# A change to a kernel

A Trainium2 kernel in Tile. Each change is traced through the code before it is run; then its result is given, and at the end why.

## The inputs

The reference program's inputs, by name, type and shape:

~~~text
x: float32 [8, 100, 512]
ctx_1024: float32 [8, 722, 512]
L0_attn_Wi: float32 [512, 512]
L0_attn_bi: float32 [512]
L0_attn_Wg: float32 [512, 512]
L0_attn_bg: float32 [512]
L0_attn_Wo: float32 [512, 512]
L0_attn_bo: float32 [512]
L0_xattn_gamma_media: float32 [512]
L0_xattn_beta_media: float32 [512]
L0_xattn_gamma_lat: float32 [512]
L0_xattn_beta_lat: float32 [512]
L0_xattn_Wq: float32 [512, 1024]
L0_xattn_bq: float32 [1024]
L0_xattn_Wkv: float32 [512, 2048]
L0_xattn_bkv: float32 [2048]
L0_xattn_Wo: float32 [1024, 512]
L0_xattn_bo: float32 [512]
L0_ffn_Wr: float32 [512, 8]
L0_ffn_br: float32 [8]
L0_ffn_W1: float32 [8, 512, 2048]
L0_ffn_W2: float32 [8, 2048, 512]
~~~

## The kernel

This version passes the check below. Parts that the changes do not touch are left out, as marked.

~~~python
from contextlib import ExitStack
import concourse.bass as bass
import concourse.tile as tile
from concourse import mybir
from concourse.masks import make_identity
from concourse._compat import with_exitstack
F32 = mybir.dt.float32
FR = mybir.dt.float32r
F16 = mybir.dt.float16
I32 = mybir.dt.int32
U32 = mybir.dt.uint32
AF = mybir.ActivationFunctionType
ALU = mybir.AluOpType
AX = mybir.AxisListType
PSUM = bass.MemoryType.PSUM
DRAM = bass.MemoryType.DRAM
P = 128
B, TQ, D = 8, 100, 512
NT = B * TQ
KD = D // P
M = 722
S = M + TQ
NKT = 7
H, DH = 8, 128
INNER = H * DH
NE, FF = 8, 2048
EPS = 1e-5
# ... lines 28 to 33 stand in the diff
        self.tc, self.nc, self.io = tc, tc.nc, io
        nc = tc.nc
        self.const = ctx.enter_context(tc.tile_pool(name="const", bufs=1))
        self.dram = ctx.enter_context(tc.tile_pool(name="scratch", bufs=1, space=DRAM))
        self.ps = ctx.enter_context(tc.tile_pool(name="ps", bufs=2, space=PSUM))
        self.small = ctx.enter_context(tc.tile_pool(name="small", bufs=4))
        self.ident = self.const.tile([P, P], F32, name="ident")
        make_identity(nc, self.ident)
        self.nw = 0
        self.mhalf = self.const.tile([P, 8], F32, name="mhalf")
        nc.gpsimd.memset(self.mhalf, -0.5)
    def pools(self, st):
        return lambda n, bufs, side="left": st.enter_context(
            self.tc.tile_pool(name=n, bufs=bufs, side=side, reuse_waits="tile"))
    def big(self, name):
        return self.ps.tile([P, 2, 512], F32, tag="big", name=name)
    def acc(self, name):
        return self.ps.tile([P, 512], F32, tag="acc", name=name)
    def tr(self, name):
        return self.ps.tile([P, 4, P], F32, tag="tr", name=name)
    def split(self, hi, lo, src):
        self.nc.scalar.copy(hi, src)
        self.nc.vector.tensor_tensor(lo, src, hi.bitcast(F32), ALU.subtract)
    def mm3(self, out, pairs):
        n = len(pairs)
        for i, ((ah, al), (bh, bl)) in enumerate(pairs):
            self.nc.tensor.matmul(out, al, bh, start=(i == 0), stop=False)
            self.nc.tensor.matmul(out, ah, bl, start=False, stop=False)
            self.nc.tensor.matmul(out, ah, bh, start=False, stop=(i == n - 1))
    def rows_bcast(self, pool, src, n, parts, name):
        t = pool.tile([parts, n], F32, name=name)
        self.nc.sync.dma_start(t, src.rearrange("(o n) -> o n", o=1).to_broadcast([parts, n]))
        return t
    def rstd(self, out, var, n, parts):
        self.nc.vector.tensor_scalar(out, var, EPS, None, ALU.add)
        self.nc.gpsimd.tensor_tensor(out, out, self.mhalf[:parts, :n], ALU.pow)
    def stats(self, mv, src, parts):
        st = self.small.tile([P, 6], F32, tag="st", name="st")
        self.nc.vector.bn_stats(st[:parts], src)
        self.nc.vector.bn_aggr(mv, st[:parts])
    def norm(self, out, src, parts, act=False):
        mv = self.small.tile([P, 2], F32, tag="mv", name="mv")[:parts]
        r = self.small.tile([P, 1], F32, tag="r", name="r")[:parts]
        self.stats(mv, src, parts)
        self.rstd(r, mv[:, 1:2], 1, parts)
        if act:
            self.nc.vector.scalar_tensor_tensor(mv[:, 0:1], mv[:, 0:1], -1.0, r, ALU.mult, ALU.mult)
# ... lines 81 to 83 left out
    def norm_affine(self, out, src, g, b, parts):
        mv = self.small.tile([P, 2], F32, tag="mv", name="mv")[:parts]
# ... lines 86 to 95 left out
    def weight(self, raws, splits, src, name):
        i = self.nw
        self.nw += 1
        raw = raws[i % len(raws)].tile([P, 4, 512], F32, tag="wraw", name=name + "_raw")
        self.nc.sync.dma_start(raw, src)
        sp = splits[i % len(splits)]
        hi = sp.tile([P, 4, 512], FR, tag="whi", name=name + "_hi")
        lo = sp.tile([P, 4, 512], FR, tag="wlo", name=name + "_lo")
        self.split(hi, lo, raw)
        return hi, lo
    def phase_ab(self, cst):
        nc, tc, io = self.nc, self.tc, self.io
        self.x1d = self.dram.tile([B, TQ, D], F32, name="x1d")
# ... lines 109 to 111 left out
        with ExitStack() as st:
            pool = self.pools(st)
            one, t2, wp = pool("ab1", 1), pool("abt", 3), pool("abw", 3)
# ... lines 115 to 121 left out
            def piece(w, et, name):
                raw = wp.tile([P, KD, 256], F32, tag="wraw", name=name + "_raw")
# ... lines 124 to 128 left out
            def weight(src, name):
                hi = wp.tile([P, 4, 512], FR, tag="whi", name=name + "_hi")
                lo = wp.tile([P, 4, 512], FR, tag="wlo", name=name + "_lo")
                for i in range(2):
                    raw = wp.tile([P, 2, 512], F32, tag="wraw", name=f"{name}_raw{i}")
                    k = slice(2 * i, 2 * i + 2)
                    nc.sync.dma_start(raw, src[:, k, :])
                    self.split(hi[:, k, :], lo[:, k, :], raw)
                return hi, lo
# ... lines 138 to 149 left out
            xs = [load_x(0), load_x(1)]
# ... lines 151 to 157 left out
            xs = [load_x(2), load_x(3)]
            wo = weight(io["WoT"].rearrange("(k p) e -> p k e", p=P), "wo")
# ... lines 160 to 187 left out
                x = a2.tile([TQ, D], F32, tag="xr", name=f"xr{b}")
# ... lines 189 to 198 left out
            def latents2(b, y):
                c = slice(b * TQ, (b + 1) * TQ)
                self.transpose_split(lnT[0][:, :, c], lnT[1][:, :, c], y, TQ, f"lnp{b}")
                t0 = a2.tile([TQ, D], FR, tag="ln0", bufs=1, name=f"ln0_{b}")
# ... lines 203 to 214 left out
            def q_heads(hp, hf):
                if hf == 0:
                    qTs[hp] = [t2.tile([P, 2, NT], FR, tag=f"h{i}", name=f"qT{i}_{hp}") for i in range(2)]
# ... lines 218 to 227 left out
            def q_keys(hp, hf):
                c = slice(hf * 400, hf * 400 + 400)
                w, q = wqk[hp // 2][1], qTs[hp]
                for dt in range(KD):
# ... lines 232 to 241 left out
                    for j in range(2):
                        eng = nc.scalar.copy if j else nc.vector.tensor_copy
# ... lines 244 to 251 left out
            ys = {}
# ... lines 253 to 296 left out
    def media(self, cst):
        pool = self.pools(cst)
        self.rawp, self.xta = pool("craw", 8, "right"), pool("cxta", 1, "right")
        self.raws, self.xts = {}, {}
    def load_rows(self, b):
        for kt in range(6):
            n = min(P, M - kt * P)
            self.raws[b, kt] = self.rawp.tile([P, D], F32, tag="raw", name=f"raw{b}_{kt}")
            self.nc.sync.dma_start(self.raws[b, kt][:n], self.io["ctx"][b, kt * P:kt * P + n, :])
    def load_latents(self, b):
        self.xts[b] = [(self.xtb if b % 2 else self.xta).tile([P, KD, S], FR, tag=f"xt{i}", name=f"xt{i}_{b}") for i in range(2)]
# ... lines 308 to 310 left out
        self.load_latents(b)
        self.load_rows(b)
    def media_norm(self, b, kt):
        n = min(P, M - kt * P)
        x = self.raws[b, kt][:n]
        self.norm_affine(x, x, self.gm[:n], self.bm[:n], n)
    def media_turn(self, b, kt):
        n = min(P, M - kt * P)
        c = slice(kt * P, kt * P + n)
        self.transpose_split(self.xts[b][0][:, :, c], self.xts[b][1][:, :, c], self.raws[b, kt][:n], n, f"xp{b}_{kt}")
    def prep(self, b, kt):
        self.media_norm(b, kt)
# ... lines 323 to 329 stand in the diff
            self.xtb, qp, two, xnp, one = pool("cxtb", 1), pool("cq", 2), pool("c2", 2), pool("cxn", 9), pool("c1", 1)
            self.init_slots(one)
            groups = [(0, (128, 128)), (256, (128, 128)), (512, (128, 128, 32))]
            raws, xts, xns = self.raws, self.xts, {}
            def keys(b, kt):
                if kt == 6:
                    n = S - 6 * P
                    t = xnp.tile([P, D], FR, tag="x6", bufs=2, name=f"x6_{b}")
                    nc.gpsimd.memset(t[32:64].bitcast(F32), 0.0)
                    for i in range(2):
                        nc.sync.dma_start(t[64 * i:64 * i + n].bitcast(F32), self.lnd[i, b, 6 * P - M:])
                    xns[b, kt] = t
                    return
                t = [xnp.tile([P, D], FR, tag=f"xn{i}", name=f"xn{i}_{b}_{kt}") for i in range(2)]
                xns[b, kt] = t
                n = min(P, M - kt * P)
                nc.scalar.copy(t[0][:n], raws[b, kt][:n])
# ... lines 347 to 349 left out
            def keys_low(b, kt):
                if kt < 6:
                    n = min(P, M - kt * P)
                    t = xns[b, kt]
                    nc.vector.tensor_tensor(t[1][:n], raws.pop((b, kt))[:n], t[0][:n].bitcast(F32), ALU.subtract)
            def queries(u):
                b, (r0, rows) = u // 3, groups[u % 3]
                n = sum(rows)
                raw = qp.tile([P, KD, 288], F32, tag="qraw", bufs=2, name=f"qraw{u}")
                nc.sync.dma_start(raw[:, :, :n], self.qpd[b // 4][:, :, b % 4, r0:r0 + n])
                t = qp.tile([P, KD, 576], FR, tag="q", name=f"q_{u}")
                nc.scalar.copy(t[:, :, :n], raw[:, :, :n])
                nc.vector.tensor_tensor(t[:, :, 320:], raw[:, :, :256], t[:, :, :256].bitcast(F32), ALU.subtract)
                if n > 256:
                    nc.vector.tensor_tensor(t[:, :, 288:320], raw[:, :, 256:], t[:, :, 256:288].bitcast(F32), ALU.subtract)
                return t
            class Rows:
                def __init__(me, u, j, at):
                    me.u, me.j, me.at, me.n = u, j, at, groups[u % 3][1][j]
                    me.c = slice(j * P, j * P + me.n)
                def products(me):
                    u, j, n, q, xt = me.u, me.j, me.n, qs[me.u], xts[me.u // 3]
                    sp = self.big(f"s{u}_{j}")
                    for i, (k0, k1) in enumerate(((0, 512), (512, S))):
                        o = sp[:n, i, :k1 - k0]
                        if n == P:
                            self.mm3(o, [((q[:, k, j * P:j * P + P], q[:, k, 320 + j * P:320 + j * P + P]), (xt[0][:, k, k0:k1], xt[1][:, k, k0:k1])) for k in range(KD)])
# ... lines 377 to 393 left out
                def max(me):
                    n = me.n
                    me.mx = self.small.tile([P, 1], F32, tag="mx", name="mx")[:n]
                    me.sm = self.small.tile([P, 1], F32, tag="sm", name="sm")[:n]
                    nc.vector.tensor_reduce(me.mx, me.s[:n], AX.X, ALU.max)
                    nc.vector.tensor_scalar(me.mx, me.mx, -SCALE, None, ALU.mult)
                def exp(me):
                    nc.scalar.activation(me.a[:me.n, :S], me.s[:me.n], AF.Exp, bias=me.mx, scale=SCALE, accum_out=me.sm)
# ... lines 402 to 406 left out
                def turn(me):
                    n = me.n
                    me.t = {}
                    for k0, k1 in ((0, 4), (4, 7)) if n == P else ((0, 7),):
                        t = self.tr(f"at{me.u}_{me.j}_{k0}")
                        if n < P:
                            t = t.rearrange("p k n -> p (k n)")[:, :NKT * n].rearrange("p (k n) -> p k n", n=n)
                        for k in range(k0, k1):
                            nc.tensor.transpose(t[:, k - k0, :n], me.a[:n, k * P:(k + 1) * P], self.ident[:n, :n])
                        me.t[k0] = t[:, :k1 - k0, :n]
                def high(me, k0, k1):
                    nc.scalar.copy(me.at[0][:, k0:k1, me.c], me.t[k0])
                def low(me, k0, k1):
                    nc.vector.tensor_tensor(me.at[1][:, k0:k1, me.c], me.t[k0], me.at[0][:, k0:k1, me.c].bitcast(F32), ALU.subtract)
# ... lines 421 to 423 left out
            class Values:
                def __init__(me, u, at):
                    me.u, me.at, me.b, me.n = u, at, u // 3, sum(groups[u % 3][1])
                    me.ot = two.tile([P, KD, 288], F32, tag="ot", name=f"ot{u}")
                    me.o = {}
                def products(me, dt):
                    at, n = me.at, me.n
                    d = slice(dt * P, (dt + 1) * P)
                    o = me.o[dt] = self.acc(f"o{me.u}_{dt}")[:, :n]
                    for kt in range(6):
                        x = xns[me.b, kt]
                        nc.tensor.matmul(o, x[1][:, d], at[0][:, kt, :n], start=(kt == 0), stop=False)
                        nc.tensor.matmul(o, x[0][:, d], at[1][:, kt, :n], start=False, stop=False)
                        nc.tensor.matmul(o, x[0][:, d], at[0][:, kt, :n], start=False, stop=False)
                    x = xns[me.b, 6]
                    nc.tensor.matmul(o, x[:118, d], at[0][:118, 6, :n], start=False, stop=False)
                    nc.tensor.matmul(o, x[:54, d], at[1][:54, 6, :n], start=False, stop=True)
# ... lines 441 to 448 stand in the diff
                copy = products
            class Norms:
                def __init__(me, u):
                    b = u // 3 + 1
                    me.tiles = [(raws[b, kt], min(P, M - kt * P)) for kt in range(u % 3 * 2, u % 3 * 2 + 2)] if b < B else []
                def stats(me):
                    if not me.tiles:
                        return
                    me.mv = self.small.tile([P, 2, 2], F32, tag="mv2", name="mv2")
                    me.r = self.small.tile([P, 2], F32, tag="r2", name="r2")
                    st = self.small.tile([P, 2, 6], F32, tag="st2", name="st2")
                    n = min(n for x, n in me.tiles)
                    for i, (x, n) in enumerate(me.tiles):
                        nc.vector.bn_stats(st[:n, i, :], x[:n])
                    for i, (x, n) in enumerate(me.tiles):
                        nc.vector.bn_aggr(me.mv[:n, i, :], st[:n, i, :])
                    if n == P:
                        self.rstd(me.r, me.mv[:, :, 1], 2, P)
                    else:
                        for i, (x, n) in enumerate(me.tiles):
                            self.rstd(me.r[:n, i:i + 1], me.mv[:n, i, 1:2], 1, n)
                def center(me):
                    for i, (x, n) in enumerate(me.tiles):
                        nc.vector.scalar_tensor_tensor(x[:n], x[:n], me.mv[:n, i, 0:1], self.gm[:n], ALU.subtract, ALU.mult)
                def scale(me):
                    for i, (x, n) in enumerate(me.tiles):
                        nc.vector.scalar_tensor_tensor(x[:n], x[:n], me.r[:n, i:i + 1], self.bm[:n], ALU.mult, ALU.add)
            def turn_media(u, i):
                b = u // 3 + 1
                if b < B:
                    self.media_turn(b, u % 3 * 2 + i)
            def unit(u, v, norm):
                b = u // 3
                if u % 3 == 0 and b + 1 < B:
                    self.load_latents(b + 1)
                if (u + 1) % 3 == 0 and b + 2 < B:
                    self.load_rows(b + 2)
                self.fill_slots(u)
                at = [two.tile([P, NKT, 288], FR, tag=f"at{i}", name=f"at{i}_{u}") for i in range(2)]
                r = [Rows(u, j, at) for j in range(len(groups[u % 3][1]))]
# ... lines 489 to 542 left out
                v.copy(2)
                v.products(3)
                v.copy(3)
# ... lines 546 to 552 left out
            norm.stats()
            norm.center()
            with tc.manual_schedule(engines=MANUAL):
                for u in range(3 * B):
                    at, norm = unit(u, v, norm)
                    v = Values(u, at)
                for dt in range(KD):
                    v.products(dt)
                    v.copy(dt)
    def init_slots(self, one):
        nc = self.nc
        W, NO = D + 4, 6
        self.xsd = self.dram.tile([NE * P, W], F32, name="xsd")
        self.xod = self.dram.tile([NO * P, W], F32, name="xod")
        empty = one.tile([P, W], F32, name="empty")
        nc.gpsimd.memset(empty, 0.0)
        nc.gpsimd.memset(empty[:, D + 1:D + 2].bitcast(U32), 4 * NT)
        self.empty = empty
    def fill_slots(self, i):
        if i < NE:
            self.nc.sync.dma_start(self.xsd[i * P:(i + 1) * P, :], self.empty)
        elif i < NE + 6:
            self.nc.sync.dma_start(self.xod[(i - NE) * P:(i - NE + 1) * P, :], self.empty)
    def phase_de(self):
        nc, tc, io = self.nc, self.tc, self.io
        NO, W = 6, D + 4
        with ExitStack() as st:
            pool = self.pools(st)
            raws, splits = [], []
            for i in range(4):
                if i < 2:
                    raws.append(pool(f"er{i}", 1))
                splits.append(pool(f"es{i}", 1))
            one = pool("e1", 1)
# ... lines 587 to 740 stand in the diff
            V.tensor_copy(nb, nbi)
            V.tensor_scalar(nb, nb, -1.0, 0.0, ALU.add, ALU.max)
            V.tensor_tensor_scan(inc, one8, nb, 0.0, ALU.mult, ALU.add)
            c6 = d1.tile([1, NO, NE], F32, name="c6")
            nc.gpsimd.iota(c6, [[1, NO], [0, NE]], base=0, channel_multiplier=0, allow_small_or_imprecise_dtypes=True)
            V.tensor_tensor(c6, inc[0:1].rearrange("p (o e) -> p o e", o=1).to_broadcast([1, NO, NE]), c6, ALU.is_le)
            ef = d1.tile([1, NO], F32, name="ef")
            V.tensor_reduce(ef, c6, AX.X, ALU.add)
            V.tensor_scalar(eo, ef, float(NE - 1), None, ALU.min)
            V.tensor_copy(nov, inc[0:1, NE - 1:NE])
            V.tensor_tensor(base, inc, nb, ALU.subtract)
# ... lines 752 to 764 stand in the diff
        with ExitStack() as st:
            pool = self.pools(st)
            two, three = pool("x2", 2), pool("x3", 3)
            loaded = {}
            rows = {}
            def fetch(i):
                x = two.tile([P, W], F32, tag="xb", bufs=4, name=f"xb{i}")
                src = self.xsd[i * P:(i + 1) * P, :] if i < NE else self.xod[(i - NE) * P:(i - NE + 1) * P, :]
                nc.sync.dma_start(x, src)
                rows[i] = x
            def begin(i):
                xT = [two.tile([P, KD, P], FR, tag=f"bT{j}", name=f"bT{j}_{i}") for j in range(2)]
                x, y = rows[i], two.tile([P, D], F32, tag="bn", name=f"bn{i}")
                nc.scalar.activation(y, x[:, :D], AF.Identity, bias=x[:, D + 2:D + 3], scale=x[:, D + 3:])
                self.transpose_split(xT[0], xT[1], y, P, f"bx{i}")
                return xT
            def block(i, e, xT, nxt):
                x = rows.pop(i)
                w1 = io["W1"][e] if isinstance(e, int) else io["W1"][bass.ds(e, 1)].rearrange("o d f -> (o d) f")
                w2 = io["W2"][e] if isinstance(e, int) else io["W2"][bass.ds(e, 1)].rearrange("o d f -> (o d) f")
                hT, hs, out = {}, {}, None
                def turn(c):
                    t = [two.tile([P, 4, P], FR, tag=f"hT{c}{j}", bufs=1, name=f"hT{j}_{i}_{c}") for j in range(2)]
                    self.transpose_split(t[0], t[1], hs[c], P, f"hx{i}_{c}")
                    hT[c] = t
                if nxt is not None:
                    fetch(nxt)
                for c in range(4):
                    w = self.weight(*wp, w1[:, c * 512:(c + 1) * 512].rearrange("(k p) f -> p k f", p=P), f"w1_{i}_{c}")
                    if c % 2 == 0:
                        a2 = self.big(f"h{i}_{c}")
                    a = a2[:, c % 2, :]
                    self.mm3(a, [((xT[0][:, k, :], xT[1][:, k, :]), (w[0][:, k, :], w[1][:, k, :])) for k in range(KD)])
                    hs[c] = three.tile([P, 512], F32, tag="h", name=f"h{i}_{c}")
                    nc.scalar.activation(hs[c], a, AF.Gelu)
                    if c:
                        turn(c - 1)
                    if c == 2 and nxt is not None:
                        out = begin(nxt)
                y = self.acc(f"y{i}")
                for c in range(4):
                    w = self.weight(*wp, w2[c * 512:(c + 1) * 512, :].rearrange("(k p) d -> p k d", p=P), f"w2_{i}_{c}")
                    if c == 1:
                        turn(3)
                    for k in range(4):
                        ah, al, bh, bl = hT[c][0][:, k, :], hT[c][1][:, k, :], w[0][:, k, :], w[1][:, k, :]
                        nc.tensor.matmul(y, al, bh, start=(c == k == 0), stop=False)
                        nc.tensor.matmul(y, ah, bl, start=False, stop=False)
                        nc.tensor.matmul(y, ah, bh, start=False, stop=(c == k == 3))
                nc.vector.scalar_tensor_tensor(x[:, :D], y, x[:, D:D + 1], x[:, :D], ALU.mult, ALU.add)
                nc.gpsimd.indirect_dma_start(
                    out=io["out"][:, :], out_offset=bass.IndirectOffsetOnAxis(ap=x.bitcast(U32)[:, D + 1:D + 2], axis=0),
                    in_=x[:, :D], in_offset=None, bounds_check=NT - 1, oob_is_err=False)
                return out
            sp = [mybir.EngineType.SP]
            expert = lambda j: nc.values_load(eo[0:1, j:j + 1], engines=sp, min_val=0, max_val=NE - 1)
            fetch(0)
# ... lines 822 to 831 stand in the diff
                for j in range(2, 6):
                    fetch(NE + j)
                    block(NE + j, expert(j), begin(NE + j), None)
@with_exitstack
def kernel_body(ctx: ExitStack, tc: tile.TileContext, io):
    k = Kern(ctx, tc, io)
    with ExitStack() as cst:
        k.phase_ab(cst)
        k.phase_c(cst)
    k.phase_de()
    return k
def kernel(**inputs):
# ... lines 844 to 848 left out
    host = {
# ... lines 850 to 856 left out
        "WkT": wkv[:, :INNER].T, "Wv": wkv[:, INNER:], "bv": a["L0_xattn_bkv"][INNER:],
        "Wox": a["L0_xattn_Wo"], "box": a["L0_xattn_bo"],
        "Wr": a["L0_ffn_Wr"], "br": a["L0_ffn_br"],
# ... lines 860 to 862 left out
    arrays, io = {}, {}
    for name, v in host.items():
        v = np.ascontiguousarray(v)
        arrays["in_" + name] = v
        io[name] = nc.dram_tensor("in_" + name, v.shape, mybir.dt.from_np(v.dtype), kind="ExternalInput").ap()
    io["out"] = nc.dram_tensor("out", (NT, D), F32, kind="ExternalOutput").ap()
    with tile.TileContext(nc) as tc:
        kernel_body(tc, io)
    r = run_bass_kernel_spmd(nc, [arrays], core_ids=[0])
    return r.results[0]["out"].reshape(B, TQ, D)
~~~

## The check

Each version is built for the chip and then run in the instruction-level simulator with its race detector on. The run must end, and the outputs must be finite and agree with the reference within bounds. A version can fail by a data race, a semaphore race, a deadlock, NaN or inf, wrong values, a read of memory that it has not written, or a refusal by the build. The simulator fills memory that was never written with NaN and refuses most reads of bytes that still belong to an earlier tile. Tile gives a tile its slot at its first write; tiles of one tag take their slots in the order in which the code first writes them, while other ready work may be reordered; a deadlock over slots is found when the kernel is built.

## Change 1, to the kernel above

~~~diff
--- before.py
+++ after.py
@@ -28,6 +28,8 @@
 SCALE = DH ** -0.5
 ROWS = H * TQ
 NMORE = 6
+HALF = 384, 416
+NTT = 7
 MANUAL = {mybir.EngineType.PE, mybir.EngineType.DVE, mybir.EngineType.Activation}
 class Kern:
     def __init__(self, ctx, tc, io):
@@ -323,7 +325,7 @@
         self.media_turn(b, kt)
     def phase_c(self, cst):
         nc, tc, io = self.nc, self.tc, self.io
-        self.otd = [self.dram.tile([P, KD, 4, ROWS], F32, name=f"otd{i}") for i in range(2)]
+        self.otd = [self.dram.tile([P, KD, H, n], F32, name=f"otd{i}") for i, n in enumerate(HALF)]
         with ExitStack() as st:
             pool = self.pools(st)
             ap = pool("ca", 3, "right")
@@ -441,8 +443,30 @@
                 def copy(me, dt):
                     (nc.scalar.copy if dt % 2 else nc.vector.tensor_copy)(me.ot[:, dt, :me.n], me.o[dt])
                     if dt == KD - 1:
-                        r0 = groups[me.u % 3][0]
-                        nc.sync.dma_start(self.otd[me.b // 4][:, :, me.b % 4, r0:r0 + me.n], me.ot[:, :, :me.n])
+                        me.store()
+                def store(me):
+                    r0, t0 = groups[me.u % 3][0], me.b * TQ
+                    cut = min(max(HALF[0] - t0, 0), TQ)
+                    for half, a, z in ((0, 0, cut), (1, cut, TQ)):
+                        off, runs = t0 - half * HALF[0], []
+                        for h in range(H):
+                            q0, q1 = max(a, r0 - h * TQ), min(z, r0 + me.n - h * TQ)
+                            if q0 >= q1:
+                                continue
+                            if runs and runs[-1][2:] == (q0, q1) and r0 <= runs[-1][0] * TQ and (h + 1) * TQ <= r0 + me.n:
+                                runs[-1] = (runs[-1][0], h + 1, q0, q1)
+                            else:
+                                runs.append((h, h + 1, q0, q1))
+                        for h0, h1, q0, q1 in runs:
+                            dst = self.otd[half][:, :, h0:h1, off + q0:off + q1]
+                            if h1 - h0 == 1:
+                                o = h0 * TQ - r0
+                                nc.sync.dma_start(dst[:, :, 0, :], me.ot[:, :, o + q0:o + q1])
+                            else:
+                                o = h0 * TQ - r0
+                                src = me.ot[:, :, o:o + (h1 - h0) * TQ].rearrange("p k (h q) -> p k h q", q=TQ)
+                                for k in range(KD):
+                                    nc.sync.dma_start(dst[:, k], src[:, k, :, q0:q1])
             class Nothing:
                 def products(me, dt):
                     pass
@@ -587,154 +611,230 @@
             self.nw = 0
             eo = one.tile([1, NO], I32, name="eo")
             nov = one.tile([1, 1], I32, name="nov")
-            xs = one.tile([TQ, B, W], F32, name="xs")
-            slot = one.tile([TQ, B], U32, name="slot")
-            self.oslot = one.tile([TQ, B], U32, name="oslot")
+            xs = one.tile([P, NTT, W], F32, name="xs")
+            slot = one.tile([P, NTT], U32, name="slot")
+            self.oslot = one.tile([P, NTT], U32, name="oslot")
             wp = (raws, splits)
             more = st.enter_context(ExitStack())
             self.dense(wp, xs, slot, eo, nov, more)
             self.experts(wp, xs, slot, eo, nov)
     def dense(self, wp, xs, slot, eo, nov, more):
         nc, tc, io = self.nc, self.tc, self.io
-        W, NO = D + 4, 6
+        W, NO, V = D + 4, 6, nc.vector
         with ExitStack() as st:
             pool = self.pools(st)
             orp, op = self.pools(more)("dor", 2, "right"), self.pools(more)("dop", 2, "right")
             d1, two, small = pool("d1", 1), pool("d2", 2), self.small
-            def loads(hf, hp):
-                raw = orp.tile([P, KD, 4, 200], F32, tag="oraw", name=f"oraw{hf}{hp}")
-                nc.sync.dma_start(raw, self.otd[hf][:, :, :, hp * 200:(hp + 1) * 200])
+            def loads(half, hp):
+                n = HALF[half]
+                raw = orp.tile([P, KD, 2, HALF[1]], F32, tag="oraw", name=f"oraw{half}{hp}")
+                nc.sync.dma_start(raw[:, :, :, :n], self.otd[half][:, :, 2 * hp:2 * hp + 2, :])
                 return raw
-            def value_weight(i):
-                return self.weight(*wp, io["Wv"][:, i * 512:(i + 1) * 512].rearrange("(k p) e -> p k e", p=P), f"wv{i}")
-            def out_weight(i):
-                return self.weight(*wp, io["Wox"][i * 512:(i + 1) * 512, :].rearrange("(h p) d -> p h d", p=P), f"wox{i}")
+            def weight(i, src, name):
+                raw = wp[0][i % 2].tile([P, 4, 512], F32, tag="wraw", name=name + "_raw")
+                nc.sync.dma_start(raw, src)
+                hi = wp[1][i].tile([P, 4, 512], FR, tag="whi", name=name + "_hi")
+                lo = wp[1][i].tile([P, 4, 512], FR, tag="wlo", name=name + "_lo")
+                return raw, hi, lo
+            def weight_high(w):
+                for i in range(2):
+                    k = slice(2 * i, 2 * i + 2)
+                    nc.scalar.copy(w[1][:, k], w[0][:, k])
+            def weight_low(w, eng):
+                for i in range(4):
+                    eng.tensor_tensor(w[2][:, i], w[0][:, i], w[1][:, i].bitcast(F32), ALU.subtract)
+            wv = [weight(i, io["Wv"][:, i * 512:(i + 1) * 512].rearrange("(k p) e -> p k e", p=P), f"wv{i}") for i in range(2)]
             raws = {(0, 0): loads(0, 0), (0, 1): loads(0, 1)}
-            wv, wo = [value_weight(0), value_weight(1)], []
+            wo = [weight(2 + i, io["Wox"][i * 512:(i + 1) * 512, :].rearrange("(h p) d -> p h d", p=P), f"wox{i}") for i in range(2)]
             bv = d1.tile([P, H], F32, name="bv")
             nc.sync.dma_start(bv, io["bv"].rearrange("(t p) -> p t", p=P), allow_slow_non_contiguous=True)
             wr = d1.tile([P, KD, NE], F32, name="wr")
             nc.sync.dma_start(wr, io["Wr"].rearrange("(k p) e -> p k e", p=P), allow_slow_non_contiguous=True)
-            box = self.rows_bcast(d1, io["box"], D, TQ, "box")
-            br = self.rows_bcast(d1, io["br"], NE, TQ, "br")
-            iot = d1.tile([TQ, NE], F32, name="iot")
+            box = self.rows_bcast(d1, io["box"], D, P, "box")
+            br = self.rows_bcast(d1, io["br"], NE, P, "br")
+            iot = d1.tile([P, NE], F32, name="iot")
             nc.gpsimd.iota(iot, [[1, NE]], base=0, channel_multiplier=0, allow_small_or_imprecise_dtypes=True)
-            tok = d1.tile([TQ, B], U32, name="tok")
-            nc.gpsimd.iota(tok, [[TQ, B]], base=0, channel_multiplier=1)
+            tok = d1.tile([P, NTT], U32, name="tok")
+            nc.gpsimd.iota(tok, [[P, NTT]], base=0, channel_multiplier=1)
             nc.gpsimd.tensor_copy(xs[:, :, D + 1].bitcast(U32), tok)
-            tri = d1.tile([TQ, TQ], F16, name="tri")
-            ones = d1.tile([TQ, TQ], F16, name="ones")
+            tri = d1.tile([P, P], F16, name="tri")
+            ones = d1.tile([P, P], F16, name="ones")
             nc.gpsimd.memset(ones, 1.0)
-            nc.gpsimd.affine_select(tri, ones, [[1, TQ]], ALU.is_ge, 0.0, base=0, channel_multiplier=-1)
-            oh = d1.tile([TQ, B, NE], F16, name="oh")
-            cum = d1.tile([TQ, B + 1, NE], F16, name="cum")
-            nc.vector.memset(cum[:, 0, :], 0.0)
-            t8 = lambda n, dt=F32: d1.tile([TQ, 8], dt, name=n)
-            eid, rank = t8("eid"), t8("rank")
-            ovs = {}
-            V = nc.vector
-            def values(hf, h):
-                hp, j = h // 2, h % 2
+            nc.gpsimd.affine_select(tri, ones, [[1, P]], ALU.is_ge, 0.0, base=0, channel_multiplier=-1)
+            oh = d1.tile([P, NTT, NE], F16, name="oh")
+            cum = d1.tile([P, NTT, NE], F16, name="cum")
+            t7 = lambda n, dt=F32: d1.tile([P, NTT], dt, name=n)
+            eid, rank = t7("eid"), t7("rank")
+            for t in (oh, cum, eid, rank):
+                nc.gpsimd.memset(t, 0.0)
+            ovs, ots, acc, ox, xrT, ys, lgs, e128 = {}, {}, {}, {}, {}, {}, {}, {}
+            rows = lambda t: min(P, NT - t * P)
+            def turn_in(half, h):
+                hp, j, n = h // 2, h % 2, HALF[half]
+                if j == 0 and (half, hp) not in raws:
+                    raws[half, hp] = loads(half, hp)
+                t = ots[half, h] = [op.tile([P, KD, HALF[1]], FR, tag=f"ot{i}", name=f"ots{i}_{half}{h}")[:, :, :n] for i in range(2)]
+                src = raws[half, hp][:, :, j, :n]
+                nc.scalar.copy(t[0], src)
+                for eng, k in ((nc.gpsimd, slice(3, 4)), (V, slice(0, 3))):
+                    eng.tensor_tensor(t[1][:, k], src[:, k], t[0][:, k].bitcast(F32), ALU.subtract)
+            def values(half, h):
+                e = slice(h % 4 * P, (h % 4 + 1) * P)
+                w, f = wv[h // 4], ots.pop((half, h))
+                a = acc[half, h] = self.acc(f"ov{half}{h}")[:, :HALF[half]]
+                self.mm3(a, [((w[1][:, k, e], w[2][:, k, e]), (f[0][:, k, :], f[1][:, k, :])) for k in range(KD)])
+            def values_out(half, h):
+                hp, j, n = h // 2, h % 2, HALF[half]
                 if j == 0:
-                    ovs[hf, hp] = [two.tile([P, 2, 400], FR, tag=f"ov{i}", bufs=6, name=f"ov{i}_{hf}{hp}") for i in range(2)]
-                    n = 4 * hf + hp + 1
-                    if 1 < n < 8:
-                        raws[n // 4, n % 4] = loads(n // 4, n % 4)
-                    if h in (4, 6) and hf == 0:
-                        wo.append(out_weight(h // 2 - 2))
-                e = slice(h % 4 * P, (h % 4 + 1) * P)
-                w, ov = wv[h // 4], ovs[hf, hp]
-                t = [op.tile([P, KD, 4, TQ], FR, tag=f"ot{i}", name=f"ots{i}_{hf}{h}") for i in range(2)]
-                self.split(t[0], t[1], raws[hf, hp][:, :, :, j * TQ:(j + 1) * TQ])
-                a = self.big(f"ov{hf}{h}")[:, 0, :400]
-                f = [y.rearrange("p k b q -> p k (b q)") for y in t]
-                self.mm3(a, [((w[0][:, k, e], w[1][:, k, e]), (f[0][:, k, :], f[1][:, k, :])) for k in range(KD)])
+                    ovs[half, hp] = [two.tile([P, 2, HALF[1]], FR, tag=f"ov{i}", bufs=6, name=f"ov{i}_{half}{hp}")[:, :, :n] for i in range(2)]
+                ov, a = ovs[half, hp], acc.pop((half, h))
                 nc.scalar.activation(ov[0][:, j, :], a, AF.Identity, bias=bv[:, h:h + 1])
                 V.scalar_tensor_tensor(ov[1][:, j, :], a, bv[:, h:h + 1], ov[0][:, j, :].bitcast(F32), ALU.add, ALU.subtract)
-            def project(b, between=()):
-                ov = [ovs[b // 4, i] for i in range(4)]
-                c = slice(b % 4 * TQ, (b % 4 + 1) * TQ)
-                x = two.tile([TQ, D], F32, tag="x1", name=f"x1_{b}")
-                nc.sync.dma_start(x, self.x1d[b])
-                nc.gpsimd.tensor_tensor(x, x, box, ALU.add)
-                a = self.big(f"ox{b}")[:TQ, 0, :]
-                between = list(between)
+            def project(t, between=None):
+                half, n = int(t > 2), rows(t)
+                ov = [ovs[half, i] for i in range(4)]
+                c = slice(t * P - half * HALF[0], t * P - half * HALF[0] + n)
+                x = two.tile([P, D], F32, tag="x1", name=f"x1_{t}")
+                nc.sync.dma_start(x[:n], self.x1d.rearrange("b t d -> (b t) d")[t * P:t * P + n, :])
+                nc.gpsimd.tensor_tensor(x[:n], x[:n], box[:n], ALU.add)
+                ps = self.big(f"ox{t}")
+                ox[t] = ps, x
+                a = ps[:n, 0, :]
                 for h in range(H):
-                    t, w = ov[h // 2], wo[h // 4]
-                    for i, (m, n) in enumerate(((1, 0), (0, 1), (0, 0))):
-                        nc.tensor.matmul(a, t[m][:, h % 2, c], w[n][:, h % 4, :], start=(h == i == 0), stop=(h == H - 1 and i == 2))
-                    if h >= 3 and between:
-                        between.pop(0)()
-                for f in between:
-                    f()
-                row = xs[:, b, :]
-                V.tensor_tensor(row[:, :D], x, a, ALU.add)
-                mv = small.tile([P, 2], F32, tag="mv", name="mv")[:TQ]
-                self.stats(mv, row[:, :D], TQ)
-                self.rstd(row[:, D + 3:], mv[:, 1:2], 1, TQ)
-                y = ys[b] = two.tile([TQ, D], F32, tag="y", name=f"y{b}")
-                V.tensor_scalar(y, row[:, :D], mv[:, 0:1], row[:, D + 3:], ALU.subtract, ALU.mult)
+                    v, w = ov[h // 2], wo[h // 4]
+                    for i, (m, g) in enumerate(((1, 0), (0, 1), (0, 0))):
+                        nc.tensor.matmul(a, v[m][:, h % 2, c], w[1 + g][:, h % 4, :], start=(h == i == 0), stop=(h == H - 1 and i == 2))
+                    for f in (between or {}).get(h, ()):
+                        f()
+            def add(t):
+                n, (ps, x) = rows(t), ox[t]
+                row = xs[:n, t, :]
+                V.tensor_tensor(row[:, :D], x[:n], ps[:n, 0, :], ALU.add)
+                mv = small.tile([P, 2], F32, tag="mv", name="mv")[:n]
+                self.stats(mv, row[:, :D], n)
+                self.rstd(row[:, D + 3:], mv[:, 1:2], 1, n)
+                y = ys[t] = two.tile([P, D], F32, tag="y", name=f"y{t}")
+                V.tensor_scalar(y[:n], row[:, :D], mv[:, 0:1], row[:, D + 3:], ALU.subtract, ALU.mult)
                 V.scalar_tensor_tensor(row[:, D + 2:D + 3], mv[:, 0:1], -1.0, row[:, D + 3:], ALU.mult, ALU.mult)
-            xrT, ys = {}, {}
-            def turn(b):
-                y = ys[b]
-                t = self.tr(f"xr{b}")
+            def turn(t):
+                n, y = rows(t), ys.pop(t)
+                ps = self.tr(f"xr{t}")
                 for k in range(KD):
-                    nc.tensor.transpose(t[:, k, :TQ], y[:, k * P:(k + 1) * P], self.ident[:TQ, :TQ])
-                xrT[b] = two.tile([P, KD, TQ], F32, tag="xrT", name=f"xrT{b}")
-                nc.scalar.copy(xrT[b], t[:, :, :TQ])
-            def route(b):
-                lg = self.acc(f"lg{b}")[:TQ, :NE]
+                    nc.tensor.transpose(ps[:, k, :n], y[:n, k * P:(k + 1) * P], self.ident[:n, :n])
+                xrT[t] = two.tile([P, KD, P], F32, tag="xrT", name=f"xrT{t}")
+                nc.scalar.copy(xrT[t][:, :, :n], ps[:, :, :n])
+            def logits(t):
+                n, x = rows(t), xrT.pop(t)
+                lg = lgs[t] = ox[t][0][:n, 1, :NE]
                 for k in range(KD):
-                    nc.tensor.matmul(lg, xrT[b][:, k, :], wr[:, k, :], start=(k == 0), stop=(k == KD - 1))
-                pr = small.tile([TQ, NE], F32, tag="pr", name="pr")
-                V.tensor_tensor(pr, lg, br, ALU.add)
+                    nc.tensor.matmul(lg, x[:, k, :n], wr[:, k, :], start=(k == 0), stop=(k == KD - 1))
+            def choose(t):
+                n = rows(t)
+                pr = small.tile([P, NE], F32, tag="pr", name="pr")[:n]
+                V.tensor_tensor(pr, lgs.pop(t), br[:n], ALU.add)
                 nc.scalar.activation(pr, pr, AF.Sigmoid)
-                m8 = small.tile([TQ, 8], F32, tag="m8", name="m8")
-                i8 = small.tile([TQ, 8], U32, tag="i8", name="i8")
+                m8 = small.tile([P, 8], F32, tag="m8", name="m8")[:n]
+                i8 = small.tile([P, 8], U32, tag="i8", name="i8")[:n]
                 V.max_with_indices(m8, i8, pr)
-                V.tensor_copy(eid[:, b:b + 1], i8[:, 0:1])
-                V.tensor_scalar(oh[:, b, :], iot, eid[:, b:b + 1], None, ALU.is_equal)
-                V.tensor_tensor(cum[:, b + 1, :], cum[:, b, :], oh[:, b, :], ALU.add)
-                nc.gpsimd.tensor_copy(xs[:, b, D:D + 1], m8[:, 0:1])
-            def place(b):
-                pk = self.acc(f"pk{b}")[:TQ, :NE]
-                nc.tensor.matmul(pk, tri, oh[:, b, :], start=True, stop=False)
-                nc.tensor.matmul(pk, ones, cum[:, b, :], start=False, stop=True)
-                junk = small.tile([TQ, NE], F32, tag="junk", name="junk")
-                far = small.tile([TQ, 1], F32, tag="far", name="far")
-                r = rank[:, b:b + 1]
-                V.scalar_tensor_tensor(junk, pk, -1.0, oh[:, b, :], ALU.add, ALU.mult, accum_out=r)
+                V.tensor_copy(eid[:n, t:t + 1], i8[:, 0:1])
+                V.tensor_scalar(oh[:n, t, :], iot[:n], eid[:n, t:t + 1], None, ALU.is_equal)
+                if t + 1 < NTT:
+                    V.tensor_tensor(cum[:n, t + 1, :], cum[:n, t, :], oh[:n, t, :], ALU.add)
+                e128[t] = small.tile([P, 1], F32, tag="e128", name="e128")[:n]
+                V.tensor_scalar(e128[t], eid[:n, t:t + 1], float(P), None, ALU.mult)
+                nc.gpsimd.tensor_copy(xs[:n, t, D:D + 1], m8[:, 0:1])
+            def count(t):
+                n = rows(t)
+                pk = ox[t][0][:n, 1, NE:2 * NE]
+                nc.tensor.matmul(pk, tri[:n, :n], oh[:n, t, :], start=True, stop=False)
+                nc.tensor.matmul(pk, ones[:, :n], cum[:, t, :], start=False, stop=True)
+            def place(t):
+                n, pk = rows(t), ox.pop(t)[0][:rows(t), 1, NE:2 * NE]
+                junk = small.tile([P, NE], F32, tag="junk", name="junk")[:n]
+                far = small.tile([P, 1], F32, tag="far", name="far")[:n]
+                r = rank[:n, t:t + 1]
+                V.scalar_tensor_tensor(junk, pk, -1.0, oh[:n, t, :], ALU.add, ALU.mult, accum_out=r)
                 V.tensor_scalar(far, r, float(P), 65536.0, ALU.is_ge, ALU.mult)
-                V.scalar_tensor_tensor(far, eid[:, b:b + 1], float(P), far, ALU.mult, ALU.add)
-                V.tensor_tensor(slot[:, b:b + 1], far, r, ALU.add)
+                V.scalar_tensor_tensor(slot[:n, t:t + 1], far, r, e128.pop(t), ALU.add, ALU.add)
                 nc.gpsimd.indirect_dma_start(
-                    out=self.xsd[:, :], out_offset=bass.IndirectOffsetOnAxis(ap=slot[:, b:b + 1], axis=0),
-                    in_=xs[:, b, :], in_offset=None, bounds_check=NE * P - 1, oob_is_err=False)
-            for h in range(H):
-                values(0, h)
-            steps = lambda b: [lambda: turn(b), lambda: None, lambda: route(b), lambda: None, lambda: place(b)]
-            for b in range(4):
-                project(b, steps(b - 1) if b else ())
-                values(1, b)
-            values(1, 4)
-            turn(3)
-            values(1, 5)
-            route(3)
-            values(1, 6)
-            place(3)
-            values(1, 7)
+                    out=self.xsd[:, :], out_offset=bass.IndirectOffsetOnAxis(ap=slot[:n, t:t + 1], axis=0),
+                    in_=xs[:n, t, :], in_offset=None, bounds_check=NE * P - 1, oob_is_err=False)
+            def head(half, h):
+                values(half, h)
+                nh = half * H + h + 2
+                if nh < 2 * H:
+                    turn_in(nh // H, nh % H)
+                values_out(half, h)
+            with tc.manual_schedule(engines=MANUAL):
+                weight_high(wv[0])
+                weight_low(wv[0], V)
+                turn_in(0, 0)
+                turn_in(0, 1)
+                weight_high(wv[1])
+                weight_low(wv[1], nc.gpsimd)
+                for h in range(H):
+                    head(0, h)
+                    if h == 2:
+                        weight_high(wo[0])
+                        weight_low(wo[0], nc.gpsimd)
+                    if h == 4:
+                        weight_high(wo[1])
+                        weight_low(wo[1], V)
+                head(1, 0)
+                project(0)
+                head(1, 1)
+                add(0)
+                head(1, 2)
+                turn(0)
+                project(1)
+                logits(0)
+                choose(0)
+                head(1, 3)
+                count(0)
+                place(0)
+                add(1)
+                head(1, 4)
+                turn(1)
+                project(2)
+                logits(1)
+                choose(1)
+                head(1, 5)
+                count(1)
+                place(1)
+                add(2)
+                head(1, 6)
+                turn(2)
+                head(1, 7)
+                logits(2)
+                choose(2)
+                project(3, {4: [lambda: count(2), lambda: place(2)]})
+                add(3)
+                project(4, {5: [lambda: turn(3)], 7: [lambda: logits(3)]})
+                choose(3)
+                add(4)
+                project(5, {3: [lambda: count(3), lambda: place(3)], 5: [lambda: turn(4)], 7: [lambda: logits(4)]})
+                choose(4)
+                add(5)
+                project(6, {4: [lambda: count(4), lambda: place(4)], 7: [lambda: turn(5), lambda: logits(5)]})
+                add(6)
+                choose(5)
+                count(5)
+                place(5)
+                turn(6)
+                logits(6)
+                choose(6)
+                count(6)
+                place(6)
             more.close()
             wp[0].extend(self.pools(more)(f"er{2 + i}", 1, "right") for i in range(NMORE))
             self.nw = 4
-            for b in range(4, B):
-                project(b, steps(b - 1) if b > 4 else ())
-            for f in steps(B - 1):
-                f()
-            tot = self.acc("total")[:TQ, :NE]
-            nc.tensor.matmul(tot, ones, cum[:, B, :], start=True, stop=True)
-            sel = d1.tile([TQ, B, NE], F32, name="sel")
-            ri, k, nb, nbi, inc, base, bt, one8, far8 = t8("ri", I32), t8("kk"), t8("nb"), t8("nbi", I32), t8("inc"), t8("base"), t8("bt"), t8("one8"), t8("far8")
+            tot = self.acc("total")[:, :NE]
+            nc.tensor.matmul(tot, ones, cum[:, NTT - 1, :], start=True, stop=False)
+            nc.tensor.matmul(tot, ones, oh[:, NTT - 1, :], start=False, stop=True)
+            sel = d1.tile([P, NTT, NE], F32, name="sel")
+            t8 = lambda n, dt=F32: d1.tile([P, NE], dt, name=n)
+            ri, k, bt, far7 = t7("ri", I32), t7("kk"), t7("bt"), t7("far7")
+            nb, nbi, inc, base, one8 = t8("nb"), t8("nbi", I32), t8("inc"), t8("base"), t8("one8")
             V.memset(one8, 1.0)
             V.tensor_scalar(nbi, tot, float(P - 1), None, ALU.add)
             V.tensor_scalar(nbi, nbi, 7, None, ALU.logical_shift_right)
@@ -752,13 +852,12 @@
             V.tensor_copy(ri, rank)
             V.tensor_scalar(ri, ri, 7, None, ALU.logical_shift_right)
             V.tensor_copy(k, ri)
-            V.tensor_tensor(sel, oh, base.rearrange("p (o e) -> p o e", o=1).to_broadcast([TQ, B, NE]), ALU.mult)
+            V.tensor_tensor(sel, oh, base.rearrange("p (o e) -> p o e", o=1).to_broadcast([P, NTT, NE]), ALU.mult)
             V.tensor_reduce(bt, sel, AX.X, ALU.add)
             V.scalar_tensor_tensor(bt, bt, float(P), rank, ALU.mult, ALU.add)
-            V.tensor_scalar(far8, k, 0.0, 65536.0, ALU.is_equal, ALU.mult)
-            V.scalar_tensor_tensor(bt, bt, -float(P), far8, ALU.add, ALU.add)
-            oslot = self.oslot
-            V.tensor_copy(oslot, bt)
+            V.tensor_scalar(far7, k, 0.0, 65536.0, ALU.is_equal, ALU.mult)
+            V.scalar_tensor_tensor(bt, bt, -float(P), far7, ALU.add, ALU.add)
+            V.tensor_copy(self.oslot, bt)
     def experts(self, wp, xs, slot, eo, nov):
         nc, tc, io = self.nc, self.tc, self.io
         W = D + 4
@@ -822,10 +921,11 @@
             st = begin(0)
             for i in range(NE + 2):
                 if i == 1:
-                    for b in range(B):
+                    for t in range(NTT):
+                        n = min(P, NT - t * P)
                         nc.gpsimd.indirect_dma_start(
-                            out=self.xod[:, :], out_offset=bass.IndirectOffsetOnAxis(ap=self.oslot[:, b:b + 1], axis=0),
-                            in_=xs[:, b, :], in_offset=None, bounds_check=6 * P - 1, oob_is_err=False)
+                            out=self.xod[:, :], out_offset=bass.IndirectOffsetOnAxis(ap=self.oslot[:n, t:t + 1], axis=0),
+                            in_=xs[:n, t, :], in_offset=None, bounds_check=6 * P - 1, oob_is_err=False)
                 st = block(i, i if i < NE else expert(i - NE), st, i + 1 if i < NE + 1 else None)
             more = nc.values_load(nov[0:1, 0:1], min_val=0, max_val=6)
             with tc.If(more > 2):
~~~

### Trace

1. The diff in order.
   - Constants: `HALF = 384, 416` and `NTT = 7` are new.
   - `phase_c`: each `self.otd` becomes `[P, KD, H, n]`.
   - `copy`/`store`: one output DMA becomes several, with indices from `runs`.
   - `phase_de`: `xs`, `slot` and `oslot` become 128-partition tiles over 7 token tiles.
   - `dense`: new `loads`, `weight`, `turn_in`, `values`, `values_out`, `project`, `add`, `turn`, `logits`, `choose`, `count` and `place`. Logits and counts now live in bank 1 of the `big` tile of `project`. The sequence is hand-written under `tc.manual_schedule(engines=MANUAL)`.
   - Totals: `tot` sums `cum[:, 6]` and `oh[:, 6]`; of the later tiles, `ri`, `kk`, `bt` and `far7` have 7 columns.
   - `experts`: the overflow scatter covers 7 tiles with `:n`.

2. Does `store` put each row where `loads` reads it? For b=0, group 0 (r0=0, n=256), cut=100. Heads 0 and 1 merge into (0,2,0,100), and head 2 gives (2,3,0,56). For b=3, t0=300 and cut=84. Half 0 gets q 0..84 at offset 300, so columns 300..384. Half 1 has off=-84 and q 84..100, so columns 0..16. In group 1 (r0=256), head 2 begins at q=56 with o=-56, so the source starts at column 0. Head 3 is not merged into a run starting at head 2, because 256 <= 200 is false. For b=7, half 1 has off=316 and ends at 416. The indices cover both tensors exactly.

3. Are partial rows written before they are read? Tile 6 has 800-768=32 rows. `oh`, `cum`, `eid` and `rank` are memset in full. `count` contracts all 128 rows of `cum[:, t, :]`, and `tri[:n, :n]` against `oh[:n, t, :]`. `cum[:n, t+1]` is written for t=0..5, where n=128, so `cum[:, 6]` is complete. `tot` adds `oh[:, 6]`, whose rows 32..127 hold zero. The full-width `oslot` arithmetic reads initialized `rank`, and the scatters take `:n`. Nothing unwritten is read here.

4. Do the weight slots close? `raw` uses `wp[0][i % 2]`, each pool holding one slot. `wo[0]` waits for `weight_high(wv[0])` and `weight_low(wv[0], V)`, which need only the first load. `wo[1]` waits for the gpsimd subtraction of `wv[1]`. `hi` and `lo` use pools 0..3, one tile each. The loads (0,0) and (0,1) are issued before the `wo` loads on SP, so `turn_in` is not held behind them. No cycle arises.

5. Does the `ov` tag, `bufs=6`, jam? Half 0 takes four slots, (1,0) and (1,1) take the other two. The seventh, (1,2), is first written by ACT in `head(1, 4)`, before `project(2)`, which is the last reader of (0,0). PE, after `values(1, 4)`, runs `turn(1)` and then `project(2)`. `turn(1)` needs y1 from the earlier `add(1)`. Its evacuation on ACT is not awaited by `project(2)`. PE therefore reaches the last read of (0,0), and ACT continues afterwards. This holds only because the waiting engine differs from the releasing one.

6. Do the smaller rings close? `ot` has two slots per tag. `turn_in(0, 2)` follows `values(0, 0)` in `head(0, 0)`. `acc` has two slots, and each `values` is followed by its own `values_out`. `oraw` (0,2) is asked for by `turn_in(0, 4)` in `head(0, 2)`, after both heads of (0,0) have been split. These close.

7. Space changes, per partition: `oraw` goes from 12800 to 13312 bytes per slot, `ot` from 6400 to 6656, and `ov` from 3200 to 3328. `xs` shrinks from 16512 to 14448. Growth of these three is 1024+1024+1536 bytes before the 2064 saved, so it is small.

8. Does sharing bank 1 between logits and count break accumulation? `logits(t)` writes columns 0..7, and `count(t)` then starts a group at columns 8..15. The Trainium skill's PSUM page says `first_mm` clears the bank's bits, not its data. The logits group has already stopped, so its values remain. `choose(t)` comes before `count(t)` in the code in each case, and bank-level dependencies order DVE against PE.

9. How long does each `ox` tile live? `big` draws `[P, 2, 512]` F32, two banks, from `ps` with `bufs=2`. The tile of `project(t)` is first written by its h=0 matmul. Its last accesses are `count(t)` on PE and the DVE read in `place(t)`. Thus ox[t+2] needs `place(t)` to be over. No other `big` tile appears in this block.
   - First trips: ox[0] and ox[1] take slots 0 and 1. Before `project(2)` come `count(0)` and `place(0)`. Closed.
   - Middle: `project(3)` needs `place(1)`, listed after `head(1, 5)`. Closed. `project(4)` needs `place(2)`, run inside `project(3)` after h=4. Closed.

10. Does `project(5)` follow `place(3)`? The line is `project(5, {3: [lambda: count(3), lambda: place(3)], ...})`. In `project`, `ps = self.big(...)` is followed by the loop `for h in range(H)`, whose matmuls for a given h are issued before `(between or {}).get(h, ())`. PE order is therefore ox[5] h=0, 1, 2, 3 (12 matmuls), and only then `count(3)`. At h=0 the slots belong to ox[3] and ox[4]. ox[3] still has `count(3)` and `place(3)` to come, so it cannot be released.

11. Could something break that circle? `count(3)` writes ox[3] and depends on `oh` and `cum`, not on ox[5]. A free scheduler could issue it early. PE, however, is in `MANUAL`, and these lines lie inside `manual_schedule`, so PE keeps code order. The h=0 matmul of ox[5] waits for release of ox[3], while the `count(3)` that precedes the release stands behind that same matmul. The cycle is closed on one queue, and no timing opens it.

12. `project(6)` repeats the pattern: it needs the slot of ox[4], yet `count(4)` and `place(4)` run after its h=4. That is a second cycle behind the first.

13. Weighing: the output split, partial rows, `ov` ring and shared PSUM bank all close. The slot cycle at ox[5] is certain on every schedule that keeps PE in code order, and slot deadlocks are found during the build, before any data value matters. The forecast is a deadlock over the `big` slots.

Verdict before the run: it deadlocks (chance of passing: 4 in 100).

### Result

The version deadlocked.

~~~text
DeadlockException: Deadlock detected!
Tile w2_1_0_raw_9197 (needed by I-9198, InstDMACopy from kernel.py::102) is waiting for a slot of tag 'wraw' of pool 'er0' (bufs=1); all of that tag's slots are held by w2_0_0_raw_8968.
Tile w2_1_1_raw_9215 (needed by I-9216, InstDMACopy from kernel.py::102) is waiting for a slot of tag 'wraw' of pool 'er1' (bufs=1); all of that tag's slots are held by w2_0_1_raw_8986.
Tile w2_0_0_hi_8970 (needed by I-8972, InstTensorCopy from kernel.py::57) is waiting for a slot of tag 'whi' of pool 'es0' (bufs=1); all of that tag's slots are held by w1_0_0_hi_8849.
Tile w2_0_1_hi_8988 (needed by I-8990, InstTensorCopy from kernel.py::57) is waiting for a slot of tag 'whi' of pool 'es1' (bufs=1); all of that tag's slots are held by w1_0_1_hi_8870.
Tile w1_0_2_hi_8899 (needed by I-8901, InstTensorCopy from kernel.py::57) is waiting for a slot of tag 'whi' of pool 'es2' (bufs=1); all of that tag's slots are held by wox0_hi_7859.
Tile ox5_8583 (needed by I-8584, InstMatmult from kernel.py::706) is waiting for a slot of tag 'big' of pool 'ps' (bufs=2); all of that tag's slots are held by ox3_8473, ox4_8521.
Tile w1_0_3_hi_8940 (needed by I-8942, InstTensorCopy from kernel.py::57) is waiting for a slot of tag 'whi' of pool 'es3' (bufs=1); all of that tag's slots are held by wox1_hi_7863.
Tile w1_1_2_raw_9126 (needed by I-9127, InstDMACopy from kernel.py::102) is waiting for a slot of tag 'wraw' of pool 'er6' (bufs=1); all of that tag's slots are held by w1_0_2_raw_8897.
Tile w1_1_3_raw_9167 (needed by I-9168, InstDMACopy from kernel.py::102) is waiting for a slot of tag 'wraw' of pool 'er7' (bufs=1); all of that tag's slots are held by w1_0_3_raw_8938.
Tile w2_1_2_raw_9242 (needed by I-9243, InstDMACopy from kernel.py::102) is waiting for a slot of tag 'wraw' of pool 'er2' (bufs=1); all of that tag's slots are held by w2_0_2_raw_9013.
[cut]
~~~

## Trying a fix

Steps 10 and 11 found this: `ox5_8583`, needed by I-8584 `InstMatmult` at line 706, waits for `big` of `ps` (bufs=2), held by `ox3_8473` and `ox4_8521`. Step 12's twin at `project(6)` needs the same cure. The list is cut.

~~~diff
--- before.py
+++ after.py
@@ -813,8 +813,12 @@
                 choose(3)
                 add(4)
-                project(5, {3: [lambda: count(3), lambda: place(3)], 5: [lambda: turn(4)], 7: [lambda: logits(4)]})
+                count(3)
+                place(3)
+                project(5, {5: [lambda: turn(4)], 7: [lambda: logits(4)]})
                 choose(4)
                 add(5)
-                project(6, {4: [lambda: count(4), lambda: place(4)], 7: [lambda: turn(5), lambda: logits(5)]})
+                count(4)
+                place(4)
+                project(6, {7: [lambda: turn(5), lambda: logits(5)]})
                 add(6)
                 choose(5)
~~~

`count(3)` needs only `choose(3)`, and `place(3)` then frees `ox[3]` before `project(5)`; `count(4)` and `place(4)` do the same for `project(6)`. `y`, `xrT` and `x1` keep at most two live tiles, `e128` stays below four, and no space is added. `place(5)` and `place(6)` free both `big` slots for the experts. Remaining risk lies in a race or wrong value that the deadlock hid, or in left-out lines; the closed rings outweigh it. Chance of passing: 85 in 100.

The patched version passed the check.

The pass confirms that both cycles are gone; step 12's was never run alone, so neither hunk is proven separately, and the patched version was not run on a chip. The patch cures the fault: the last uses of `ox[3]` and `ox[4]` now stand in the code before the first matmuls of `project(5)` and `project(6)`, so those matmuls can wait for them. It gives up placing these counts between those matmuls. Separate `acc` tiles for logits and counts, as before the change, are another place to mend.

## Why change 1 failed

The rule comes from the check's text and the code: a tile takes its slot at its first write, and a slot is free only after the last use of its holder, so on a queue kept in code order neither a use of the holder nor anything that such a use waits for may stand behind the write that waits. Before the change, logits and counts had `acc` tiles of their own, and the `big` tile of `project` was last read by the addition inside the same call.

On a chip. The build stops while the instructions are being ordered, so no program exists and nothing reaches a chip.

On a chip. The build stops while the instructions are being ordered, so no program exists and nothing reaches a chip.

The trace in hindsight. The forecast was right, by the real cause. Steps 10 and 11 decided it, and both hold. Step 11 took from `manual_schedule` that PE keeps code order; the result agrees with that reading. Step 12's second cycle is not named in the printed lines and was not run on its own; the patched version removes it together with the first. The pass shows no failure of the check in the parts left as the change wrote them, such as `store`, the partial rows and the shared PSUM bank. It also supports step 5, because the patched version keeps that order of `head(1, 4)` and `project(2)`.

To carry over. For a tag with `bufs=n` whose tiles are released in the order of their first writes, on queues kept in code order, find the uses of tile t and check that none of them, and nothing that they wait for, stands behind the first write of tile t+n on the queue of that write. Include steps called from inside the later tile's own loop. A use on another queue may come later in the code if nothing that it needs is held up by that write, as in step 5.
